# Raw-Bass version of a post-LN attention plus channel-mix layer, hand-synchronised over five engines and software-pipelined across the batch

A Trainium2 kernel in raw Bass, reviewed for correctness before it was run.

## The reference

~~~python
import numpy as np
import jax
import jax.numpy as jnp
def _softmax(x, axis=-1):
    return jax.nn.softmax(x, axis=axis)
def _gelu(x):
    return jax.nn.gelu(x, approximate=True)
def _silu(x):
    return jax.nn.silu(x)
def _sigmoid(x):
    return jax.nn.sigmoid(x)
def _layernorm(x, axis=-1, eps=1e-05):
    m = jnp.mean(x, axis=axis, keepdims=True)
    v = jnp.var(x, axis=axis, keepdims=True)
    return (x - m) / jnp.sqrt(v + eps)
def _scatter_add(tgt, idx, src, axis=0):
    return tgt.at[idx].add(src)
def _segment_sum(src, seg, n):
    return jax.ops.segment_sum(src, seg, n)
kernel_name = 'mk_seq_postln_d1_jaxref_r8_cfdfb7'
def setup_inputs(seed: int=0):
    np.random.seed(seed)
    _w = jnp.asarray
    def _L0_attn_setup():
        import jax, jax.numpy as jnp
        import numpy as np
        B, T, D, H, NT = (2, 256, 128, 16, 7)
        HD = D // H
        TEMP = 0.5
        key = jax.random.key(seed)
        ks = jax.random.split(key, 6)
        x = jax.random.normal(ks[0], (B, T, D), jnp.float32)
        qkv_w = jax.random.normal(ks[1], (3 * D, D), jnp.float32) / np.sqrt(D)
        out_w = jax.random.normal(ks[2], (D, D), jnp.float32) / np.sqrt(D)
        hex_w = jax.random.normal(ks[3], (6, D), jnp.float32) * 0.02
        q6_w = jax.random.normal(ks[4], (6, D), jnp.float32) * 0.02
        tr = np.zeros((NT, 6, 6), dtype=np.float32)
        for i in range(6):
            tr[i] = np.eye(6)
            tr[i, i, i] = -1.0
        tr[6] = -np.eye(6)
        transforms = jnp.asarray(tr)
        transform_weights = jax.random.normal(ks[5], (H, NT), jnp.float32) * 0.01
        hamming_lambda_logit = jnp.asarray(np.log(0.1 / 0.9), jnp.float32)
        scale_logit = jnp.zeros((), jnp.float32)
        sips_alpha = jnp.ones((1,), jnp.float32)
        sips_beta = jnp.full((1,), np.sqrt(HD), jnp.float32)
        return {'x': x, 'qkv_w': qkv_w, 'out_w': out_w, 'hex_w': hex_w, 'hamming_lambda_logit': hamming_lambda_logit, 'q6_w': q6_w, 'transforms': transforms, 'transform_weights': transform_weights, 'scale_logit': scale_logit, 'sips_alpha': sips_alpha, 'sips_beta': sips_beta}
    _L0_attn_in = _L0_attn_setup()
    def _L0_ffn_setup():
        import jax, jax.numpy as jnp
        import numpy as np
        DIM = 128
        def _reference_tuple_inner(x, W_r, W_k, W_v, mu_r, mu_k):
            B, T, C = x.shape
            x_prev = jnp.concatenate([jnp.zeros((B, 1, C), x.dtype), x[:, :-1, :]], axis=1)
            xr = mu_r * x + (1.0 - mu_r) * x_prev
            xk = mu_k * x + (1.0 - mu_k) * x_prev
            r = jax.nn.sigmoid(jnp.einsum('btc,dc->btd', xr, W_r))
            k = jnp.einsum('btc,dc->btd', xk, W_k)
            k_act = jnp.square(jax.nn.relu(k))
            out = r * jnp.einsum('btc,dc->btd', k_act, W_v)
            new_state = x[:, -1, :]
            return (out, new_state)
        key = jax.random.key(seed)
        ks = jax.random.split(key, 6)
        B, T, C = (8, 256, DIM)
        x = jax.random.normal(ks[0], (B, T, C), dtype=jnp.float32)
        s = 1.0 / np.sqrt(C)
        W_r = jax.random.uniform(ks[1], (C, C), jnp.float32, -s, s)
        W_k = jax.random.uniform(ks[2], (C, C), jnp.float32, -s, s)
        W_v = jax.random.uniform(ks[3], (C, C), jnp.float32, -s, s)
        mu_r = jax.random.uniform(ks[4], (C,), jnp.float32)
        mu_k = jax.random.uniform(ks[5], (C,), jnp.float32)
        return {'x': x, 'W_r': W_r, 'W_k': W_k, 'W_v': W_v, 'mu_r': mu_r, 'mu_k': mu_k}
    _L0_ffn_in = _L0_ffn_setup()
    _d = {'L0_attn_x': _L0_attn_in['x'], 'L0_attn_qkv_w': _L0_attn_in['qkv_w'], 'L0_attn_out_w': _L0_attn_in['out_w'], 'L0_attn_hex_w': _L0_attn_in['hex_w'], 'L0_attn_hamming_lambda_logit': _L0_attn_in['hamming_lambda_logit'], 'L0_attn_q6_w': _L0_attn_in['q6_w'], 'L0_attn_transforms': _L0_attn_in['transforms'], 'L0_attn_transform_weights': _L0_attn_in['transform_weights'], 'L0_attn_scale_logit': _L0_attn_in['scale_logit'], 'L0_attn_sips_alpha': _L0_attn_in['sips_alpha'], 'L0_attn_sips_beta': _L0_attn_in['sips_beta'], 'L0_ffn_W_r': _L0_ffn_in['W_r'], 'L0_ffn_W_k': _L0_ffn_in['W_k'], 'L0_ffn_W_v': _L0_ffn_in['W_v'], 'L0_ffn_mu_r': _L0_ffn_in['mu_r'], 'L0_ffn_mu_k': _L0_ffn_in['mu_k']}
    _x0 = _d['L0_attn_x']
    _d['L0_attn_x'] = jax.random.normal(jax.random.fold_in(jax.random.key(seed), 1), (8, 512, 128), dtype=_x0.dtype)
    del _x0
    return _d
def reference(L0_attn_x, L0_attn_qkv_w, L0_attn_out_w, L0_attn_hex_w, L0_attn_hamming_lambda_logit, L0_attn_q6_w, L0_attn_transforms, L0_attn_transform_weights, L0_attn_scale_logit, L0_attn_sips_alpha, L0_attn_sips_beta, L0_ffn_W_r, L0_ffn_W_k, L0_ffn_W_v, L0_ffn_mu_r, L0_ffn_mu_k):
    def _L0_attn_ref(x, qkv_w, out_w, hex_w, hamming_lambda_logit, q6_w, transforms, transform_weights, scale_logit, sips_alpha, sips_beta):
        import jax, jax.numpy as jnp
        import numpy as np
        B, T, D, H, NT = (2, 256, 128, 16, 7)
        HD = D // H
        TEMP = 0.5
        b, t, _ = x.shape
        qkv = (x @ qkv_w.T).reshape(b, t, 3, H, HD)
        q = jnp.transpose(qkv[:, :, 0], (0, 2, 1, 3))
        k = jnp.transpose(qkv[:, :, 1], (0, 2, 1, 3))
        v = jnpp = jnp.transpose(qkv[:, :, 2], (0, 2, 1, 3))
        raw = jnp.einsum('bhid,bhjd->bhij', q, k)
        scores = sips_alpha[0] * jnp.tanh(raw / sips_beta[0])
        soft_bits = jnp.tanh(x @ hex_w.T)
        hamming = jnp.einsum('bid,bjd->bij', soft_bits, soft_bits) / 2.0
        lam = jax.nn.sigmoid(hamming_lambda_logit)
        scores = scores + lam * hamming[:, None, :, :]
        hexc = jnp.tanh(x @ q6_w.T)
        w = jax.nn.softmax(transform_weights / TEMP, axis=-1)
        Mh = jnp.einsum('ht,tde->hde', w, transforms)
        lat = jnp.einsum('bid,hde,bje->bhij', hexc, Mh, hexc) / 6.0
        lat = lat * (jax.nn.sigmoid(scale_logit) * 2.0)
        scores = scores + lat
        causal = jnp.tril(jnp.ones((t, t), bool))
        scores = jnp.where(causal[None, None], scores, -jnp.inf)
        attn = jax.nn.softmax(scores, axis=-1)
        out = jnp.einsum('bhij,bhjd->bhid', attn, v)
        out = jnp.transpose(out, (0, 2, 1, 3)).reshape(b, t, D)
        return out @ out_w.T
    def _L0_ffn_ref(x, W_r, W_k, W_v, mu_r, mu_k):
        import jax, jax.numpy as jnp
        import numpy as np
        DIM = 128
        def _reference_tuple_inner(x, W_r, W_k, W_v, mu_r, mu_k):
            B, T, C = x.shape
            x_prev = jnp.concatenate([jnp.zeros((B, 1, C), x.dtype), x[:, :-1, :]], axis=1)
            xr = mu_r * x + (1.0 - mu_r) * x_prev
            xk = mu_k * x + (1.0 - mu_k) * x_prev
            r = jax.nn.sigmoid(jnp.einsum('btc,dc->btd', xr, W_r))
            k = jnp.einsum('btc,dc->btd', xk, W_k)
            k_act = jnp.square(jax.nn.relu(k))
            out = r * jnp.einsum('btc,dc->btd', k_act, W_v)
            new_state = x[:, -1, :]
            return (out, new_state)
        return _reference_tuple_inner(x, W_r, W_k, W_v, mu_r, mu_k)[0]
    x = L0_attn_x
    x = _layernorm(x + _L0_attn_ref(x, L0_attn_qkv_w, L0_attn_out_w, L0_attn_hex_w, L0_attn_hamming_lambda_logit, L0_attn_q6_w, L0_attn_transforms, L0_attn_transform_weights, L0_attn_scale_logit, L0_attn_sips_alpha, L0_attn_sips_beta), axis=-1)
    x = _layernorm(x + _L0_ffn_ref(x, L0_ffn_W_r, L0_ffn_W_k, L0_ffn_W_v, L0_ffn_mu_r, L0_ffn_mu_k), axis=-1)
    return x
_drawn_inputs = setup_inputs
def setup_inputs(seed=0):
    import zlib
    import numpy as np
    out = dict(_drawn_inputs(seed))
    spreads = {}
    factors = {'L0_attn_hex_w': 42.335,
     'L0_attn_q6_w': 8.0,
     'L0_attn_transforms': 8.0,
     'L0_attn_transform_weights': 27.211,
     'L0_ffn_W_r': 3.172,
     'L0_ffn_mu_r': 6.281}
    for name, (base, spread) in spreads.items():
        noise = np.random.default_rng([zlib.crc32(name.encode()), seed]).standard_normal(out[name].shape)
        drawn = base * np.exp(spread * noise) if base else spread * noise
        out[name] = jnp.asarray(drawn.astype(out[name].dtype))
    for name, factor in factors.items():
        out[name] = (out[name] * factor).astype(out[name].dtype)
    return out
~~~

## The kernel

A first version; none has passed the check yet.

The kernel computes the whole layer for eight batch elements. In each period it runs attention for batch b, prepares batch b+1 and finishes batch b-1. Scores and the Hamming and lattice biases are built from three-level bf16 splits stacked along the contraction dimension, with one bound folded in as extra bias rows instead of a running softmax maximum. A two-bank PSUM ring is shared by the bias units and every side product. Ordering is by counting semaphores, those of the ring with values that a `Ring` helper derives from the static schedule, and batches 1 to 6 run in a loop of two periods per trip.

~~~python
from contextlib import ExitStack
import concourse.bass as bass
from concourse import mybir
from concourse.alu_op_type import AluOpType as ALU
ACT = mybir.ActivationFunctionType
AX = mybir.AxisListType
F32 = mybir.dt.float32
BF16 = mybir.dt.bfloat16
DVE0_TWMAX = 8
DVE0_TW = 10
DVE0_WEIGHTS = 18
DVE0_TWT = 24
DVE0_ABS = 26
DVE0_END = 35
P = 128
LEVELS = 3
LN_EPS = 1e-5
TEMP = 0.5
QUADS = 4
PAIRS_PER_QUAD = 5
PAIRS = QUADS * PAIRS_PER_QUAD
CHUNKS_PER_QUAD = 3
CHUNKS = QUADS * CHUNKS_PER_QUAD
CHUNK_PAIRS = [[0, 1], [2, 3], [4]]
CHUNK_BUFFERS = 4
Q, K, G, J = range(4)
PREP_UNITS = {1: ["xT"], 2: ["q"], 3: ["k"], 4: ["F"], 5: ["v"], 6: ["G"]}
POST_UNITS = {5: ["oT0", "oT1"], 7: ["aT"], 8: ["y"], 11: ["x1T"], 14: ["kk", "rr"], 16: ["kv"]}
ACT_UNITS = {"xT", "q", "k", "F", "kk", "rr"}
def period_uses(post, prep, main=True):
    uses = []
    for t in range(PAIRS):
        uses += [(t, 0), (t, 1)] if main else []
        uses += PREP_UNITS.get(t, []) if prep else []
        uses += POST_UNITS.get(t, []) if post else []
    return uses
class Ring:
    def __init__(self, batches):
        self.last = batches - 1
        self.prologue = period_uses(False, True, False)
        self.first = period_uses(False, True)
        self.steady = period_uses(True, True)
        self.end = period_uses(True, False)
        self.epilogue = period_uses(True, False, False)
        assert all(len(u) % 2 == 0 for u in (self.prologue, self.first, self.steady))
    def uses(self, b):
        if not isinstance(b, int):
            return self.steady
        return {-1: self.prologue, 0: self.first, self.last: self.end,
                self.last + 1: self.epilogue}.get(b, self.steady)
    @staticmethod
    def of(uses, act):
        return sum((u in ACT_UNITS) == act for u in uses)
    def start(self, b, act):
        if isinstance(b, int) and b < 1:
            return 0 if b < 0 else self.of(self.prologue, act)
        if isinstance(b, int) and b > self.last:
            return self.start(self.last, act) + self.of(self.end, act)
        return (b - 1) * self.of(self.steady, act) + self.of(self.prologue + self.first, act)
    def place(self, b, use):
        return self.uses(b).index(use)
    def through(self, b, use):
        act = use in ACT_UNITS
        return self.start(b, act) + self.of(self.uses(b)[:self.place(b, use) + 1], act)
def build(nc, x, qkv_w, out_w, hex_w, lam_logit, q6_w, transforms, transform_weights, scale_logit,
          alpha, beta, w_r, w_k, w_v, mu_r, mu_k, out):
    B, T, D = x.shape
    H, NT = transform_weights.shape
    NB = hex_w.shape[0]
    HD = D // H
    JB = T // P
    assert D == P and H == 4 * QUADS and JB == 4 and B % 2 == 0
    QK_ROWS = LEVELS * LEVELS * HD
    LAT_ROWS = LEVELS * LEVELS * NB
    SHIFT_ROW = 2 * LAT_ROWS
    BIAS_ROWS = SHIFT_ROW + LEVELS
    HEX_J, HEX_I = 32, 96
    NP = HD * 2
    ring = Ring(B)
    with ExitStack() as ctx:
        def sb(name, shape, dt=F32):
            return ctx.enter_context(nc.sbuf_tensor(name, shape, dt))
        def sem(name):
            return ctx.enter_context(nc.semaphore(name))
        raw = ctx.enter_context(nc.psum_tensor("raw", [P, 2, 1024], F32))
        bias = ctx.enter_context(nc.psum_tensor("bias", [P, 2, 512], F32))
        sums = ctx.enter_context(nc.psum_tensor("sums", [P, 2, 512], F32))
        ident = sb("ident", [P, P])
        wqT = sb("wqT", [P, P])
        wkT = sb("wkT", [P, P])
        wvT = sb("wvT", [P, P])
        woT = sb("woT", [P, P])
        w_rT = sb("w_rT", [P, P])
        w_kT = sb("w_kT", [P, P])
        w_vT = sb("w_vT", [P, P])
        w_fT = sb("w_fT", [P, P])
        lat_map = sb("lat_map", [P, P])
        scal = sb("scal", [P, 4])
        tanhs = sb("tanhs", [P, 2])
        cols = sb("cols", [P, 8])
        mu = sb("mu", [P, 2])
        tr_sb = sb("tr_sb", [NT, NB * NB])
        tw = sb("tw", [H, NT])
        tw_max = sb("tw_max", [H, 1])
        tw_exp = sb("tw_exp", [H, NT])
        tw_sum = sb("tw_sum", [H, 1])
        tw_inv = sb("tw_inv", [H, 1])
        twT = sb("twT", [NT, H])
        lat_abs = sb("lat_abs", [NB, H])
        shift_col = sb("shift_col", [P, LEVELS, 1], BF16)
        shift_f = sb("shift_f", [P, 2])
        ones_rows = sb("ones_rows", [LEVELS, T], BF16)
        j_scale = sb("j_scale", [P, 1])
        minus_half = sb("minus_half", [P, JB])
        q_stack = [sb(f"q_stack{n}", [QK_ROWS, H * T], BF16) for n in range(2)]
        k_stack = [sb(f"k_stack{n}", [QK_ROWS, H * T], BF16) for n in range(2)]
        i_stack = [sb(f"i_stack{n}", [BIAS_ROWS, H * T], BF16) for n in range(2)]
        j_stack = [sb(f"j_stack{n}", [BIAS_ROWS, T], BF16) for n in range(2)]
        values = [sb(f"values{n}", [P, JB, H, 32]) for n in range(2)]
        probs = sb("probs", [P, CHUNK_BUFFERS, 4, T])
        w_nat = probs[:, 3, 0:2, :].rearrange("p u (n c) -> p (u n) c", c=P)
        wo_perm = probs[:, 3, 2, 0:P]
        ones = probs[:, 3, 3, :]
        shift_rows = probs[0:H, 2, 0:2, :].rearrange("p u i -> p (u i)").bitcast(BF16)[:, 0:LEVELS * T] \
            .rearrange("p (l i) -> p l i", l=LEVELS)
        x_nat = sb("x_nat", [P, JB, D])
        xT = sb("xT", [P, T])
        feats = sb("feats", [P, T])
        whole = sb("whole", [P, 4, T])
        parts = sb("parts", [P, 4, LEVELS, T], BF16)
        x_res = sb("x_res", [P, JB, D])
        sums_sb = sb("sums_sb", [P, 2, T])
        den_inv = sb("den_inv", [P, 2, JB, H // 2])
        attnT = sb("attnT", [P, T])
        res = sb("res", [P, JB, D])
        bn = sb("bn", [P, JB, 6])
        mean_var = sb("mean_var", [P, JB, 2])
        var_eps = sb("var_eps", [P, JB])
        rstd = sb("rstd", [P, JB])
        x1 = sb("x1", [P, JB, D])
        attn = x1
        x1T = sb("x1T", [P, 1 + T])
        x_diff = sb("x_diff", [P, T])
        gated = x_diff
        xk = sb("xk", [P, T])
        xr = sb("xr", [P, T])
        k_act = sb("k_act", [P, T])
        r_tanh = sb("r_tanh", [P, JB, D])
        final = sb("final", [P, JB, D])
        scratch = nc.dram_tensor("scratch", [4, LEVELS, P, T], BF16, kind="Internal").ap()
        shift_dram = nc.dram_tensor("shift_dram", [LEVELS, H, T], BF16, kind="Internal").ap()
        s_w, s_small, s_ident, s_zero = sem("w_in"), sem("small_in"), sem("ident_made"), sem("zeroed")
        s_wT, s_wT_out = sem("w_transposed"), sem("w_copied")
        s_pool0 = sem("pool_setup")
        s_tanhs, s_twexp = sem("logit_tanhs"), sem("tw_exp_made")
        s_dve0 = sem("dve_setup")
        s_twT, s_lat, s_bound = sem("tw_transposed"), sem("lattice_product"), sem("bound_product")
        s_twT_out, s_lat_out, s_consts = sem("tw_copied"), sem("lattice_copied"), sem("consts_made")
        s_shift_d, s_const_rows = sem("shift_in_dram"), sem("const_rows_in")
        s_setup_psum = sem("setup_psum_read")
        raw_ready = sem("raw_ready")
        tanh_done = sem("tanh_done")
        dve_unit = sem("dve_unit")
        act_unit = sem("act_unit")
        dve_freed = sem("dve_freed")
        act_freed = sem("act_freed")
        exp_done = sem("exp_done")
        mask_done = sem("mask_done")
        pv_done = sem("pv_done")
        sums_read = sem("sums_read")
        x_in = sem("x_in")
        j_ready = sem("j_ready")
        hi_done, mid_done = sem("hi_done"), sem("mid_done")
        rest_done, lo_done = sem("rest_done"), sem("lo_done")
        scr_in = [sem(f"scratch_in{n}") for n in range(4)]
        STACK_DMAS = [LEVELS, LEVELS, LEVELS + LEVELS * LEVELS, 2 * LEVELS]
        stack_in = [sem(f"stack_in{n}") for n in range(4)]
        xres_in = sem("xres_in")
        den_done, attn_done = sem("den_done"), sem("attn_done")
        res_done = sem("res_done")
        bn_done, aggr_done = sem("bn_done"), sem("aggr_done")
        eps_done, rstd_done = sem("eps_done"), sem("rstd_done")
        norm_done = sem("norm_done")
        diff_done = sem("diff_done")
        xk_done, xr_done = sem("xk_done"), sem("xr_done")
        kact_done = sem("kact_done")
        gate_done = sem("gate_done")
        stored = sem("stored")
        passed = sem("passed")
        block = ctx.enter_context(nc.Block())
        def pair_units(t):
            quad, p = divmod(t, PAIRS_PER_QUAD)
            if p < 2:
                return [[(4 * quad + r, 0, 0, T)] for r in (2 * p, 2 * p + 1)]
            if p < 4:
                return [[(4 * quad + r, 1, 0, 3 * P), (4 * quad + r, 3, 3 * P, P)] for r in (2 * p - 4, 2 * p - 3)]
            return [[(4 * quad + r, 2, (r % 2) * 2 * P, 2 * P) for r in (2 * u, 2 * u + 1)] for u in range(2)]
        def chunk_of(t):
            quad, p = divmod(t, PAIRS_PER_QUAD)
            return quad * CHUNKS_PER_QUAD + p // 2
        def last_pair(c):
            quad, i = divmod(c, CHUNKS_PER_QUAD)
            return quad * PAIRS_PER_QUAD + CHUNK_PAIRS[i][-1]
        def pair_probs(t):
            c = chunk_of(t)
            at = (t - (last_pair(c - 1) + 1 if c else 0)) * 2
            return probs[:, c % CHUNK_BUFFERS, at:at + 2, :]
        CHUNK_END = {last_pair(c): c for c in range(CHUNKS)}
        def stand_alone(eng):
            eng.sem_inc(passed, 1)
        @block.sync
        def _(sp):
            sp.dma_start(x_nat[:], x[0].rearrange("(n p) c -> p n c", p=P)).then_inc(x_in, 16)
            sp.dma_start(w_nat[:, 0:3, :], qkv_w.rearrange("(t p) c -> p t c", p=P)).then_inc(s_w, 16)
            for n, w in enumerate((out_w, w_r, w_k, w_v)):
                sp.dma_start(w_nat[:, 3 + n, :], w).then_inc(s_w, 16)
            sp.wait_ge(s_zero, 1)
            sp.dma_start(w_nat[0:NB, 7, :], q6_w).then_inc(s_w, 16)
            sp.dma_start(w_nat[HEX_J:HEX_J + NB, 7, :], hex_w).then_inc(s_w, 16)
            sp.dma_start(w_nat[HEX_I:HEX_I + NB, 7, :], hex_w).then_inc(s_w, 16)
            for n, s in enumerate((lam_logit, scale_logit, alpha, beta)):
                sp.dma_start(scal[:, n:n + 1], s.partition_broadcast(P)).then_inc(s_small, 16)
            sp.dma_start(mu[:, 0:1], mu_r.rearrange("(p a) -> p a", a=1)).then_inc(s_small, 16)
            sp.dma_start(mu[:, 1:2], mu_k.rearrange("(p a) -> p a", a=1)).then_inc(s_small, 16)
            sp.dma_start(tr_sb[:], transforms.rearrange("t d e -> t (d e)")).then_inc(s_small, 16)
            sp.dma_start(tw[:], transform_weights).then_inc(s_small, 16)
            sp.wait_ge(s_consts, 1)
            sp.dma_start(shift_dram.rearrange("l h i -> h l i"), shift_rows).then_inc(s_shift_d, 16)
            sp.wait_ge(s_shift_d, 16)
            for n in range(2):
                sp.dma_start(i_stack[n][SHIFT_ROW:BIAS_ROWS, :],
                             shift_dram.rearrange("l h i -> l (h i)")).then_inc(s_const_rows, 16)
                sp.dma_start(j_stack[n][SHIFT_ROW:BIAS_ROWS, :], ones_rows[:]).then_inc(s_const_rows, 16)
            def stacks(n, par):
                early = isinstance(n, int) and n == 0
                for kind in (Q, K, G, J):
                    sp.wait_ge(lo_done, 4 * n + kind + 1)
                    stand_alone(sp)
                    if not early:
                        sp.wait_ge(stack_in[kind], 16 * STACK_DMAS[kind] * n)
                    sp.dma_start(scratch[kind].rearrange("l p i -> p l i"),
                                 parts[:, kind]).then_inc(scr_in[kind], 16)
                if not (isinstance(n, int) and n < 2):
                    sp.wait_ge(raw_ready, PAIRS * (n - 1))
                    sp.wait_ge(dve_unit, ring.start(n - 1, False))
                for kind in (Q, K, G, J):
                    sp.wait_ge(scr_in[kind], 16 * (n + 1))
                    load_stack(kind, par)
            def load_stack(kind, par):
                ready = stack_in[kind]
                for lk in range(LEVELS):
                    r = lk * LEVELS * HD
                    if kind == Q:
                        sp.dma_start(q_stack[par][r:r + LEVELS * HD, :],
                                     scratch[Q].rearrange("l (d h) i -> (l d) (h i)", h=H)).then_inc(ready, 16)
                    if kind == K:
                        part = scratch[K, lk].rearrange("(d h) i -> d (h i)", h=H)
                        sp.dma_start(k_stack[par][r:r + LEVELS * HD, :],
                                     part.unsqueeze(0).broadcast_to([LEVELS, HD, H * T])).then_inc(ready, 16)
                for lj in range(LEVELS):
                    r = lj * LEVELS * NB
                    if kind == G:
                        lat = scratch[G][:, 0:NB * H, :].rearrange("l (e h) i -> l e (h i)", h=H)
                        sp.dma_start(i_stack[par][r:r + LEVELS * NB, :], lat).then_inc(ready, 16)
                        for li in range(LEVELS):
                            at = LAT_ROWS + r + li * NB
                            ham = scratch[G, li, HEX_I:HEX_I + NB, :].unsqueeze(1).broadcast_to([NB, H, T])
                            sp.dma_start(i_stack[par][at:at + NB, :].rearrange("e (h i) -> e h i", h=H),
                                         ham).then_inc(ready, 16)
                    if kind == J:
                        for at, row in ((r, 0), (LAT_ROWS + r, HEX_J)):
                            part = scratch[J, lj, row:row + NB, :]
                            sp.dma_start(j_stack[par][at:at + LEVELS * NB, :],
                                         part.unsqueeze(0).broadcast_to([LEVELS, NB, T])).then_inc(ready, 16)
            def period(b, par, post, prep):
                if post:
                    sp.wait_ge(dve_freed, ring.start(b, False))
                    stand_alone(sp)
                    sp.dma_start(x_res[:], x[b - 1].rearrange("(n p) c -> p n c", p=P)).then_inc(xres_in, 16)
                if prep:
                    stacks(b + 1, 1 - par)
                if post:
                    store(b - 1)
            def store(n):
                sp.wait_ge(norm_done, 2 * JB * (n + 1))
                stand_alone(sp)
                sp.dma_start(out[n].rearrange("(n p) c -> p n c", p=P), final[:]).then_inc(stored, 16)
                sp.wait_ge(stored, 16 * (n + 1))
                stand_alone(sp)
            stacks(0, 0)
            period(0, 0, False, True)
            with sp.Fori(1, B - 2, 2) as i:
                period(i, 1, True, True)
                period(i + 1, 0, True, True)
            period(B - 1, 1, True, False)
            sp.wait_ge(dve_freed, ring.start(B - 1, False) + ring.of(ring.end, False))
            sp.dma_start(x_res[:], x[B - 1].rearrange("(n p) c -> p n c", p=P)).then_inc(xres_in, 16)
            store(B - 1)
        @block.tensor
        def _(pe):
            def mm(o, lhsT, rhs, start=True, stop=True, **kw):
                return nc.tensor.matmul(o, lhsT, rhs, start=start, stop=stop, **kw)
            pe.wait_ge(s_ident, 1)
            pe.wait_ge(s_w, 16 * 8)
            pe.wait_ge(s_small, 16 * 8)
            pe.wait_ge(s_zero, 2)
            for n in range(8):
                src = wo_perm if n == 3 else w_nat[:, n, :]
                last = nc.tensor.transpose(raw[:, 0, n * P:(n + 1) * P], src, ident[:])
            last.then_inc(s_wT, 1)
            pe.wait_ge(s_dve0, DVE0_TW)
            nc.tensor.transpose(raw[0:NT, 1, 0:H], tw[:], ident[0:H, 0:H]).then_inc(s_twT, 1)
            pe.wait_ge(s_dve0, DVE0_TWT)
            for e in range(NB):
                last = mm(raw[0:NB, 1, 512 + e * H:512 + (e + 1) * H],
                          tr_sb[:].rearrange("t (d e) -> t d e", e=NB)[:, :, e], twT[:])
            last.then_inc(s_lat, 1)
            pe.wait_ge(s_dve0, DVE0_ABS)
            mm(raw[:, 1, 0:H], ones[0:NB, 0:P], lat_abs[:]).then_inc(s_bound, 1)
            def slot(b, use):
                n = ring.place(b, use)
                if n >= 2:
                    before = ring.uses(b)[n - 2]
                    pe.wait_ge(act_freed if before in ACT_UNITS else dve_freed, ring.through(b, before))
                elif not (isinstance(b, int) and b < 0):
                    pe.wait_ge(dve_freed, ring.start(b, False) - 1 + n)
                return bias[:, n % 2, :]
            def scores(b, par, t):
                if t == 0:
                    pe.wait_ge(stack_in[Q], 16 * STACK_DMAS[Q] * (b + 1))
                    pe.wait_ge(stack_in[K], 16 * STACK_DMAS[K] * (b + 1))
                if isinstance(b, int) and b == 0 and t < 2:
                    pe.wait_ge(s_dve0, DVE0_END)
                else:
                    pe.wait_ge(tanh_done, PAIRS * b + t - 1)
                for u, bank in enumerate(pair_units(t)):
                    for h, jb, at, n in bank:
                        last = mm(raw[:, t % 2, 512 * u + at:512 * u + at + n],
                                  k_stack[par][:, h * T + jb * P:h * T + (jb + 1) * P],
                                  q_stack[par][:, h * T + jb * P:(h + 1) * T])
                last.then_inc(raw_ready, 1)
            def biases(b, par, t):
                if t == 0:
                    pe.wait_ge(stack_in[G], 16 * STACK_DMAS[G] * (b + 1))
                    pe.wait_ge(stack_in[J], 16 * STACK_DMAS[J] * (b + 1))
                for u, bank in enumerate(pair_units(t)):
                    o = slot(b, (t, u))
                    for h, jb, at, n in bank:
                        last = mm(o[:, at:at + n], j_stack[par][:, jb * P:(jb + 1) * P],
                                  i_stack[par][:, h * T + jb * P:(h + 1) * T])
                    last.then_inc(dve_unit, 1)
            def weighted(b, par, c):
                quad, i = divmod(c, CHUNKS_PER_QUAD)
                k, s = divmod(quad, 2)
                pe.wait_ge(mask_done, CHUNKS * b + c + 1)
                if c == 0:
                    pe.wait_ge(dve_freed, ring.through(b - 1, "v"))
                if c in (0, CHUNKS // 2) and not (isinstance(b, int) and b == 0):
                    pe.wait_ge(sums_read, 2 * b - 1 + k)
                buf = probs[:, c % CHUNK_BUFFERS]
                blocks = {0: [(0, 0, T)], 1: [(1, 0, 3 * P), (3, 3 * P, P)], 2: [(2, None, 2 * P)]}[i]
                for jb, at, n in blocks:
                    for r in range(4):
                        rhs = buf[:, r, at:at + n] if at is not None else \
                            buf[:, r // 2, (r % 2) * n:(r % 2 + 1) * n]
                        last = mm(sums[32 * r:32 * r + 32, k, jb * P:T],
                                  values[par][:, jb, 4 * quad + r, :], rhs,
                                  start=(s == 0 and i == 0), stop=(s == 1 and i == 2), skip_group_check=True)
                last.then_inc(pv_done, 1)
            def four(o, lhsT, rhs):
                for n in range(JB):
                    last = mm(o[:, n * P:(n + 1) * P], lhsT[:, n * P:(n + 1) * P], rhs)
                return last
            def four_transposes(o, src):
                for n in range(JB):
                    last = nc.tensor.transpose(o[:, n * P:(n + 1) * P], src(n), ident[:])
                return last
            def side(b, use):
                nx, pv = b + 1, b - 1
                o = slot(b, use)
                done = act_unit if use in ACT_UNITS else dve_unit
                if use == "xT":
                    pe.wait_ge(x_in, 16 * (nx + 1))
                    last = four_transposes(o, lambda n: x_nat[:, n, :])
                elif use in ("q", "k"):
                    pe.wait_ge(act_freed, ring.through(b, "xT"))
                    last = mm(o, wqT[:] if use == "q" else wkT[:], xT[:])
                elif use == "F":
                    last = mm(o, w_fT[:], xT[:])
                elif use == "v":
                    last = four(o, xT, wvT[:])
                elif use == "G":
                    pe.wait_ge(act_freed, ring.through(b, "F"))
                    last = mm(o, lat_map[:], feats[:])
                elif use in ("oT0", "oT1"):
                    k = int(use[-1])
                    pe.wait_ge(sums_read, 2 * pv + 1 + k)
                    last = four_transposes(o, lambda n: sums_sb[:, k, n * P:(n + 1) * P])
                elif use == "aT":
                    pe.wait_ge(dve_freed, ring.through(b, "oT1"))
                    last = four_transposes(o, lambda n: attn[:, n, :])
                elif use == "y":
                    pe.wait_ge(dve_freed, ring.through(b, "aT"))
                    last = four(o, attnT, woT[:])
                elif use == "x1T":
                    pe.wait_ge(norm_done, 2 * JB * pv + JB)
                    last = four_transposes(o, lambda n: x1[:, n, :])
                elif use == "kk":
                    pe.wait_ge(xk_done, pv + 1)
                    last = mm(o, w_kT[:], xk[:])
                elif use == "rr":
                    pe.wait_ge(xr_done, pv + 1)
                    last = four(o, xr, w_rT[:])
                elif use == "kv":
                    pe.wait_ge(kact_done, pv + 1)
                    last = four(o, k_act, w_vT[:])
                last.then_inc(done, 1)
            def period(b, par, post, prep):
                for t in range(PAIRS):
                    if t + 1 < PAIRS:
                        scores(b, par, t + 1)
                    elif prep:
                        scores(b + 1, 1 - par, 0)
                    biases(b, par, t)
                    for use in (PREP_UNITS.get(t, []) if prep else []) + (POST_UNITS.get(t, []) if post else []):
                        side(b, use)
                    c = CHUNK_END.get(t)
                    if c is not None and c >= 2:
                        weighted(b, par, c - 2)
                    elif c is not None and post:
                        weighted(b - 1, 1 - par, CHUNKS - 2 + c)
            pe.wait_ge(s_dve0, DVE0_WEIGHTS)
            for use in ring.prologue:
                side(-1, use)
            pe.wait_ge(s_const_rows, 16 * 4)
            scores(0, 0, 0)
            period(0, 0, False, True)
            with pe.Fori(1, B - 2, 2) as i:
                period(i, 1, True, True)
                period(i + 1, 0, True, True)
            period(B - 1, 1, True, False)
            for c in (CHUNKS - 2, CHUNKS - 1):
                weighted(B - 1, 1, c)
            for t in sorted(POST_UNITS):
                for use in POST_UNITS[t]:
                    side(B, use)
        @block.scalar
        def _(act):
            act.wait_ge(s_small, 16 * 8)
            nc.scalar.activation(tanhs[:], scal[:, 0:2], ACT.Tanh, scale=0.5).then_inc(s_tanhs, 1)
            act.wait_ge(s_dve0, DVE0_TWMAX)
            nc.scalar.activation(tw_exp[:], tw[:], ACT.Exp, bias=tw_max[:], scale=1.0 / TEMP,
                                 accum_out=tw_sum[:]).then_inc(s_twexp, 1)
            def tanh(b, t):
                c = chunk_of(t)
                act.wait_ge(raw_ready, PAIRS * b + t + 1)
                if t == 0 or chunk_of(t - 1) != c:
                    if not (isinstance(b, int) and b == 0 and c < CHUNK_BUFFERS):
                        act.wait_ge(pv_done, CHUNKS * b + c - CHUNK_BUFFERS + 1)
                nc.scalar.activation(pair_probs(t), raw[:, t % 2, :].rearrange("p (u i) -> p u i", u=2),
                                     ACT.Tanh).then_inc(tanh_done, 1)
            def exp(b, c):
                act.wait_ge(dve_freed, ring.through(b, (last_pair(c), 1)))
                buf = probs[:, c % CHUNK_BUFFERS, 0:2 * len(CHUNK_PAIRS[c % CHUNKS_PER_QUAD]), :]
                nc.scalar.activation(buf, buf, ACT.Exp).then_inc(exp_done, 1)
            def side(b, use):
                nx, pv = b + 1, b - 1
                early = isinstance(b, int) and b < 0
                o = bias[:, ring.place(b, use) % 2, :]
                act.wait_ge(act_unit, ring.through(b, use))
                if use == "xT":
                    ins = nc.scalar.activation(xT[:], o, ACT.Copy)
                elif use in ("q", "k"):
                    kind = Q if use == "q" else K
                    if early:
                        act.wait_ge(s_dve0, DVE0_END)
                    else:
                        act.wait_ge(lo_done, 4 * (nx - 1) + kind + 1)
                    ins = nc.scalar.activation(whole[:, kind, :], o, ACT.Copy,
                                               scale=cols[:, 2:3] if use == "q" else 1.0)
                elif use == "F":
                    if not early:
                        act.wait_ge(j_ready, nx)
                    ins = nc.scalar.activation(feats[:], o, ACT.Tanh)
                elif use == "kk":
                    ins = nc.scalar.activation(k_act[:], o, ACT.Relu)
                elif use == "rr":
                    ins = nc.scalar.activation(r_tanh[:].rearrange("p n c -> p (n c)"), o, ACT.Tanh, scale=0.5)
                ins.then_inc(act_freed, 1)
            def period(b, par, post, prep):
                if prep:
                    act.wait_ge(act_unit, ring.through(b - 1, "xT"))
                    act.dma_start(x_nat[:], x[b + 1].rearrange("(n p) c -> p n c", p=P)).then_inc(x_in, 16)
                for t in range(PAIRS):
                    tanh(b, t)
                    for use in (PREP_UNITS.get(t - 1, []) if prep else []) + \
                            (POST_UNITS.get(t - 1, []) if post else []):
                        if use in ACT_UNITS:
                            side(b, use)
                    c = CHUNK_END.get(t)
                    if c is not None and c >= 1:
                        exp(b, c - 1)
                    elif c is not None and post:
                        exp(b - 1, CHUNKS - 1)
            for use in ring.prologue:
                if use in ACT_UNITS:
                    side(-1, use)
            period(0, 0, False, True)
            with act.Fori(1, B - 2, 2) as i:
                period(i, 1, True, True)
                period(i + 1, 0, True, True)
            period(B - 1, 1, True, False)
            exp(B - 1, CHUNKS - 1)
            for t in sorted(POST_UNITS):
                for use in POST_UNITS[t]:
                    if use in ACT_UNITS:
                        side(B, use)
        @block.gpsimd
        def _(pool):
            nc.gpsimd.memset(ident[:], 0.0).then_inc(s_pool0, 1)
            pool.wait_ge(s_pool0, 1)
            nc.gpsimd.affine_select(out=ident[:], in_=ident[:], compare_op=ALU.not_equal, fill=1.0, base=0,
                                    pattern=[[-1, P]], channel_multiplier=1).then_inc(s_ident, 1)
            for n in range(2):
                nc.gpsimd.memset(values[n][:], 0.0).then_inc(s_pool0, 1)
            pool.wait_ge(s_pool0, 3)
            for n in range(2):
                for s in range(2):
                    v = values[n][:].rearrange("p j (k s r) m -> p (j k) s r m", k=2, s=2)
                    nc.gpsimd.memset(v[:, :, s, :, NP * s + HD], 1.0).then_inc(s_pool0, 1)
            def mask(b, c):
                buf = probs[:, c % CHUNK_BUFFERS]
                i = c % CHUNKS_PER_QUAD
                blocks = {0: [buf[:, :, 0:P]], 1: [buf[:, :, 0:P], buf[:, :, 3 * P:T]],
                          2: [buf[:, 0:2, :].rearrange("p u (r i) -> p (u r) i", r=2)[:, :, 0:P]]}[i]
                pool.wait_ge(exp_done, CHUNKS * b + c + 1)
                stand_alone(pool)
                for v in blocks:
                    last = nc.gpsimd.affine_select(out=v, in_=v, compare_op=ALU.is_ge, fill=0.0, base=0,
                                                   pattern=[[0, 4], [1, P]], channel_multiplier=-1)
                last.then_inc(mask_done, 1)
            def rest(n, kind):
                pool.wait_ge(hi_done, 4 * n + kind + 1)
                w = whole[:, kind, :]
                nc.gpsimd.tensor_tensor(w, w, parts[:, kind, 0, :], ALU.subtract).then_inc(rest_done, 1)
            def lo(n, kind):
                pool.wait_ge(mid_done, 4 * n + kind + 1)
                nc.gpsimd.tensor_tensor(parts[:, kind, 2, :], whole[:, kind, :], parts[:, kind, 1, :],
                                        ALU.subtract).then_inc(lo_done, 1)
            def inv_std(n, which):
                m = 2 * n + which
                pool.wait_ge(aggr_done, JB * (m + 1))
                stand_alone(pool)
                nc.gpsimd.tensor_scalar(var_eps[:], mean_var[:, :, 1], LN_EPS, None, ALU.add).then_inc(eps_done, 1)
                pool.wait_ge(eps_done, m + 1)
                nc.gpsimd.tensor_tensor(rstd[:], var_eps[:], minus_half[:], ALU.pow).then_inc(rstd_done, 1)
            def difference(n):
                pool.wait_ge(dve_freed, ring.through(n + 1, "x1T"))
                nc.gpsimd.tensor_tensor(x_diff[:], x1T[:, 1:1 + T], x1T[:, 0:T], ALU.subtract).then_inc(diff_done, 1)
            def square(n):
                pool.wait_ge(act_freed, ring.through(n + 1, "kk"))
                nc.gpsimd.tensor_tensor(k_act[:], k_act[:], k_act[:], ALU.mult).then_inc(kact_done, 1)
            PREP = {4: [(rest, Q)], 5: [(rest, K)], 6: [(lo, Q)], 7: [(rest, G), (lo, K), (rest, J)],
                    9: [(lo, G), (lo, J)]}
            POST = {9: [(inv_std, 0)], 12: [(difference,)], 15: [(square,)], 17: [(inv_std, 1)]}
            def period(b, par, post, prep):
                for t in range(PAIRS):
                    c = CHUNK_END.get(t)
                    if c is not None and c >= 1:
                        mask(b, c - 1)
                    elif c is not None and post:
                        mask(b - 1, CHUNKS - 1)
                    for stage, *a in PREP.get(t, []) if prep else []:
                        stage(b + 1, *a)
                    for stage, *a in POST.get(t, []) if post else []:
                        stage(b - 1, *a)
            for t in sorted(PREP):
                for stage, *a in PREP[t]:
                    stage(0, *a)
            period(0, 0, False, True)
            with pool.Fori(1, B - 2, 2) as i:
                period(i, 1, True, True)
                period(i + 1, 0, True, True)
            period(B - 1, 1, True, False)
            mask(B - 1, CHUNKS - 1)
            for t in sorted(POST):
                for stage, *a in POST[t]:
                    stage(B - 1, *a)
        @block.vector
        def _(dve):
            made = [0]
            def link(ins):
                made[0] += 1
                ins.then_inc(s_dve0, 1)
                dve.wait_ge(s_dve0, made[0])
            def mark(value):
                assert made[0] == value, (made[0], value)
            v = nc.vector
            v.memset(w_nat[:, 7, :], 0.0).then_inc(s_zero, 1)
            link(v.memset(ones, 1.0))
            link(v.memset(minus_half[:], -0.5))
            link(v.memset(x1T[:, 0:1], 0.0))
            link(v.memset(lat_map[:], 0.0))
            link(v.memset(j_scale[:], 1.0))
            link(v.memset(ones_rows[:], 1.0))
            dve.wait_ge(s_small, 16 * 8)
            link(v.tensor_reduce(tw_sum[:], tw[:], AX.X, ALU.max))
            link(v.tensor_scalar(tw_max[:], tw_sum[:], -1.0 / TEMP, None, ALU.mult))
            mark(DVE0_TWMAX)
            dve.wait_ge(s_w, 16 * 8)
            for k in range(2):
                for s in range(2):
                    src = w_nat[:, 3, :].rearrange("p (k s r d) -> p k s r d", k=2, s=2, r=4)[:, k, s]
                    dst = wo_perm.rearrange("p (k r s d) -> p k r s d", k=2, s=2, r=4)[:, k, :, s]
                    last = v.tensor_copy(dst, src)
            last.then_inc(s_zero, 1)
            dve.wait_ge(s_twexp, 1)
            link(v.reciprocal(tw_inv[:], tw_sum[:]))
            link(v.tensor_scalar(tw[:], tw_exp[:], tw_inv[:], None, ALU.mult))
            mark(DVE0_TW)
            dve.wait_ge(s_wT, 1)
            for n, w in enumerate((wqT, wkT, wvT, woT, w_rT, w_kT, w_vT, w_fT)):
                src = raw[:, 0, n * P:(n + 1) * P]
                if n < 2:
                    link(v.tensor_copy(w[:].rearrange("p (d h) -> p d h", h=H),
                                       src.rearrange("p (h d) -> p d h", h=H)))
                else:
                    link(v.tensor_copy(w[:], src))
            mark(DVE0_WEIGHTS)
            dve.wait_ge(s_tanhs, 1)
            link(v.tensor_scalar(cols[:, 0:1], tanhs[:, 0:1], 0.25, 0.25, ALU.mult, ALU.add))
            link(v.tensor_scalar(cols[:, 1:2], tanhs[:, 1:2], 1.0 / NB, 1.0 / NB, ALU.mult, ALU.add))
            link(v.reciprocal(cols[:, 2:3], scal[:, 3:4]))
            link(v.tensor_copy(j_scale[HEX_J:HEX_J + NB, :], cols[HEX_J:HEX_J + NB, 0:1]))
            dve.wait_ge(s_ident, 1)
            link(v.tensor_copy(lat_map[HEX_I:P, HEX_I:P], ident[HEX_I:P, HEX_I:P]))
            dve.wait_ge(s_twT, 1)
            link(v.tensor_copy(twT[:], raw[0:NT, 1, 0:H]))
            mark(DVE0_TWT)
            dve.wait_ge(s_lat, 1)
            link(v.tensor_scalar(lat_map[0:NB, 0:NB * H], raw[0:NB, 1, 512:512 + NB * H], cols[0:NB, 1:2], None,
                                 ALU.mult))
            link(v.tensor_reduce(lat_abs[:], lat_map[0:NB, 0:NB * H].rearrange("d (e h) -> d h e", h=H), AX.X,
                                 ALU.add, apply_absolute_value=True))
            mark(DVE0_ABS)
            link(v.scalar_tensor_tensor(out=cols[:, 3:4], in0=scal[:, 2:3], scalar=-1.0, in1=scal[:, 2:3],
                                        op0=ALU.mult, op1=ALU.max))
            link(v.scalar_tensor_tensor(out=cols[:, 4:5], in0=cols[:, 0:1], scalar=float(NB), in1=cols[:, 3:4],
                                        op0=ALU.mult, op1=ALU.add))
            dve.wait_ge(s_bound, 1)
            link(v.tensor_reduce(cols[:, 5:6], raw[:, 1, 0:H], AX.X, ALU.max))
            link(v.scalar_tensor_tensor(out=cols[:, 6:7], in0=cols[:, 4:5], scalar=-1.0, in1=cols[:, 5:6],
                                        op0=ALU.mult, op1=ALU.subtract))
            link(v.tensor_copy(shift_col[:, 0], cols[:, 6:7]))
            link(v.tensor_tensor(shift_f[:, 0:1], cols[:, 6:7], shift_col[:, 0], ALU.subtract))
            link(v.tensor_copy(shift_col[:, 1], shift_f[:, 0:1]))
            link(v.tensor_tensor(shift_f[:, 1:2], shift_f[:, 0:1], shift_col[:, 1], ALU.subtract))
            link(v.tensor_copy(shift_col[:, 2], shift_f[:, 1:2]))
            for l in range(LEVELS):
                last = v.tensor_scalar(shift_rows[:, l, :], ones[0:H, :], shift_col[0:H, l], None, ALU.mult)
            last.then_inc(s_consts, 1)
            mark(DVE0_END)
            def main(b, t):
                dve.wait_ge(tanh_done, PAIRS * b + t + 1)
                for u in range(2):
                    dve.wait_ge(dve_unit, ring.through(b, (t, u)))
                    o = pair_probs(t)[:, u, :]
                    v.scalar_tensor_tensor(out=o, in0=o, scalar=scal[:, 2:3],
                                           in1=bias[:, ring.place(b, (t, u)) % 2, :], op0=ALU.mult,
                                           op1=ALU.add).then_inc(dve_freed, 1)
            def unit(b, use):
                dve.wait_ge(dve_unit, ring.through(b, use))
                return bias[:, ring.place(b, use) % 2, :]
            def hi(n, kind):
                if kind in (Q, K):
                    dve.wait_ge(act_freed, ring.through(n - 1, "qk"[kind]))
                elif kind == G:
                    dve.wait_ge(dve_freed, ring.through(n - 1, "G"))
                else:
                    dve.wait_ge(j_ready, n + 1)
                if not (isinstance(n, int) and n == 0):
                    dve.wait_ge(scr_in[kind], 16 * n)
                v.tensor_copy(parts[:, kind, 0, :], whole[:, kind, :]).then_inc(hi_done, 1)
            def mid(n, kind):
                dve.wait_ge(rest_done, 4 * n + kind + 1)
                v.tensor_copy(parts[:, kind, 1, :], whole[:, kind, :]).then_inc(mid_done, 1)
            def values_in(n, par):
                o = unit(n - 1, "v")
                if isinstance(n, int) and n < 2:
                    dve.wait_ge(s_pool0, 3 + 4)
                else:
                    dve.wait_ge(pv_done, CHUNKS * (n - 1))
                for s in range(2):
                    dst = values[par][:].rearrange("p j (k s r) m -> p (j k) s r m", k=2, s=2)
                    src = o.rearrange("p (j s r d) -> p j s r d", s=2, r=4, d=HD)
                    last = v.tensor_copy(dst[:, :, s, :, NP * s:NP * s + HD], src[:, :, s])
                last.then_inc(dve_freed, 1)
            def features(n):
                o = unit(n - 1, "G")
                if not (isinstance(n, int) and n == 0):
                    dve.wait_ge(lo_done, 4 * n)
                v.tensor_copy(whole[:, G, :], o).then_inc(dve_freed, 1)
                dve.wait_ge(act_freed, ring.through(n - 1, "F"))
                v.tensor_scalar(whole[:, J, :], feats[:], j_scale[:], None, ALU.mult).then_inc(j_ready, 1)
            def sums_out(n):
                dve.wait_ge(pv_done, CHUNKS * (n + 1))
                for k in range(2):
                    v.tensor_copy(sums_sb[:, k, :], sums[:, k, :]).then_inc(sums_read, 1)
            def normalise(n, k):
                o = unit(n + 1, f"oT{k}").rearrange("p (n q m) -> p n q m", n=JB, m=NP)
                v.reciprocal(den_inv[:, k], o[:, :, :, HD]).then_inc(den_done, 1)
                dve.wait_ge(den_done, 2 * n + k + 1)
                dst = attn[:].rearrange("p n (k q d) -> p n k q d", k=2, d=HD)[:, :, k]
                v.tensor_tensor(dst, o[:, :, :, 0:HD],
                                den_inv[:, k].unsqueeze(3).broadcast_to([P, JB, H // 2, HD]),
                                ALU.mult).then_inc(dve_freed, 1)
            def attn_out(n):
                v.tensor_copy(attnT[:], unit(n + 1, "aT")).then_inc(dve_freed, 1)
            def stats(m):
                for blk in range(JB):
                    v.bn_stats(bn[:, blk, :], res[:, blk, :]).then_inc(bn_done, 1)
                dve.wait_ge(bn_done, JB * (m + 1))
                stand_alone(dve)
                for blk in range(JB):
                    v.bn_aggr(mean_var[:, blk, :], bn[:, blk, :]).then_inc(aggr_done, 1)
            def residual(n):
                o = unit(n + 1, "y").rearrange("p (n c) -> p n c", n=JB)
                dve.wait_ge(xres_in, 16 * (n + 1))
                v.tensor_tensor(res[:], o, x_res[:], ALU.add).then_inc(dve_freed, 1)
                dve.wait_ge(dve_freed, ring.through(n + 1, "y"))
                stats(2 * n)
            def norm(n, which):
                dve.wait_ge(rstd_done, 2 * n + which + 1)
                dst = x1 if which == 0 else final
                for blk in range(JB):
                    v.tensor_scalar(dst[:, blk, :], res[:, blk, :], mean_var[:, blk, 0:1], rstd[:, blk:blk + 1],
                                    ALU.subtract, ALU.mult).then_inc(norm_done, 1)
            def x1_out(n):
                v.tensor_copy(x1T[:, 1:1 + T], unit(n + 1, "x1T")).then_inc(dve_freed, 1)
            def mix(n):
                dve.wait_ge(diff_done, n + 1)
                for dst, col, done in ((xk, 1, xk_done), (xr, 0, xr_done)):
                    v.scalar_tensor_tensor(out=dst[:], in0=x_diff[:], scalar=mu[:, col:col + 1],
                                           in1=x1T[:, 0:T], op0=ALU.mult, op1=ALU.add).then_inc(done, 1)
            def gate(n):
                o = unit(n + 1, "kv").rearrange("p (n c) -> p n c", n=JB)
                dve.wait_ge(act_freed, ring.through(n + 1, "rr"))
                v.scalar_tensor_tensor(out=gated[:].rearrange("p (n c) -> p n c", n=JB), in0=r_tanh[:], scalar=1.0, in1=o, op0=ALU.add,
                                       op1=ALU.mult).then_inc(dve_freed, 1)
                dve.wait_ge(dve_freed, ring.through(n + 1, "kv"))
                v.scalar_tensor_tensor(out=res[:], in0=gated[:].rearrange("p (n c) -> p n c", n=JB), scalar=0.5, in1=x1[:], op0=ALU.mult,
                                       op1=ALU.add).then_inc(gate_done, 1)
                dve.wait_ge(gate_done, n + 1)
                stats(2 * n + 1)
            PREP = {4: [(hi, Q)], 5: [(hi, K)], 6: [(features,), (mid, Q)], 7: [(hi, G), (mid, K), (hi, J)],
                    9: [(mid, G), (mid, J)]}
            POST = {4: [(sums_out,)], 5: [(normalise, 0), (normalise, 1)], 7: [(attn_out,)], 8: [(residual,)],
                    10: [(norm, 0)], 11: [(x1_out,)], 13: [(mix,)], 16: [(gate,)], 18: [(norm, 1)]}
            def period(b, par, post, prep):
                for t in range(PAIRS):
                    main(b, t)
                    if prep and t == 5:
                        values_in(b + 1, 1 - par)
                    for stage, *a in PREP.get(t, []) if prep else []:
                        stage(b + 1, *a)
                    for stage, *a in POST.get(t, []) if post else []:
                        stage(b - 1, *a)
            for t in sorted(PREP):
                if t == 5:
                    values_in(0, 0)
                for stage, *a in PREP[t]:
                    stage(0, *a)
            period(0, 0, False, True)
            with dve.Fori(1, B - 2, 2) as i:
                period(i, 1, True, True)
                period(i + 1, 0, True, True)
            period(B - 1, 1, True, False)
            for t in sorted(POST):
                for stage, *a in POST[t]:
                    stage(B - 1, *a)
INPUTS = ["L0_attn_x", "L0_attn_qkv_w", "L0_attn_out_w", "L0_attn_hex_w", "L0_attn_hamming_lambda_logit",
          "L0_attn_q6_w", "L0_attn_transforms", "L0_attn_transform_weights", "L0_attn_scale_logit",
          "L0_attn_sips_alpha", "L0_attn_sips_beta", "L0_ffn_W_r", "L0_ffn_W_k", "L0_ffn_W_v", "L0_ffn_mu_r",
          "L0_ffn_mu_k"]
def kernel(**inputs):
    import numpy as np
    import concourse.bacc as bacc
    from concourse import mybir as types
    from concourse.bass_utils import run_bass_kernel_spmd
    nc = bacc.Bacc("TRN2", target_bir_lowering=False, num_devices=1)
    arrays, args = {}, []
    for name in INPUTS:
        a = np.ascontiguousarray(inputs[name])
        a = a.reshape(a.shape or (1,))
        arrays[f"in_{name}"] = a
        args.append(nc.dram_tensor(f"in_{name}", a.shape, types.dt.from_np(a.dtype), kind="ExternalInput").ap())
    shape = inputs["L0_attn_x"].shape
    out = nc.dram_tensor("out", shape, types.dt.float32, kind="ExternalOutput").ap()
    build(nc, *args, out)
    return run_bass_kernel_spmd(nc, [arrays], core_ids=[0]).results[0]["out"]
~~~

## The check

The check is the build for the chip, then a run in the instruction-level simulator with its race detector on. The run must end, and the outputs must be finite and agree with the reference within bounds. The ways it can end:

A. it passes
B. a data race: two accesses to the same memory (SBUF, PSUM or DRAM) that nothing orders, a PSUM bank conflict among them
C. a semaphore race: a wait that different increments can meet, or an increment or clear that is not ordered with a wait and can change what the wait sees
D. deadlock or hang: instructions wait on each other for ever, whether the build finds the cycle, the simulator stops, or the run times out
E. NaN or inf turns up in an output or on the way
F. wrong values: finite, but they differ from the reference by more than the check allows
G. a read of memory that was never written or still holds another tile's data, or an access out of bounds
H. the build refuses the kernel: no space, an operand or instruction that the hardware rules do not allow, or a check of the builder such as low-precision accumulation
I. the chip stops the program with an error

## The review, before the run

**Least trusted place: `Ring` values with a register batch.** `uses(b)` returns `steady` for any non-integer, so `through(b - 1, …)` on the first trip (i = 1) describes period 0 as if it had post units.
- `weighted`, `ring.through(b - 1, "v")`: the value is six too low, because post adds oT0, oT1, aT, y, x1T and kv. The order still holds. `mask_done` follows `exp_done`, and that exp waited for `dve_freed` through `(b, (1, 1))`, which DVE reaches after `values_in`.
- ACT, `ring.through(b - 1, "xT")`: 3 instead of 5. In period 0 ACT itself already waited for 5 in `side(0, "xT")`, so `x_nat` is free.
- `exp(b - 1, CHUNKS - 1)`: `(19, 1)` is last in both lists, so the value is exact.

**Ring counts.** Prologue has 6 uses, first 46, steady 54, all even, so bank parity carries over. DVE frees v, oT0, oT1, G, aT, y, x1T, kv in PE's issue order. ACT frees xT, q, k, F, kk, rr in order. The last two uses before every period belong to DVE, as `start(b, False) - 1 + n` assumes.

**PSUM.** `raw` takes 4 banks, `bias` 2 and `sums` 2, eight in all. `scores(t)` waits for tanh t-2 on the same half. `sums[:, k]` is rewritten only after `sums_read` reaches 2b-1+k. `start` falls on the jb = 0 matmul, which covers all 512 columns of its quadrant. Setup reads of `raw` end before `DVE0_END`.

**Stacks and scratch.** The DMA counts 3, 3, 12 and 6 match `STACK_DMAS`. A scratch rewrite waits for all earlier stack loads. A stack rewrite waits for `raw_ready` 20(n-1) and `dve_unit` at `start(n-1)`, so both readers of batch n-2 are done. `parts` is guarded by `scr_in`.

**Probabilities.** Four chunk buffers and twelve chunks keep the index aligned across batches. `pv_done` at 12b+c-3 is exactly the previous user of the buffer. The weights, `ones` and `shift_rows` kept in buffers 2 and 3 are consumed before `s_const_rows`, which PE awaits before its first scores.

**Aliases.** For `attn = x1`, `attn_out` waits for PE's aT before `norm` writes. For `gated = x_diff`, the next `difference` waits for the next x1T, which follows `gate`. `final` has no direct wait in `norm`, but SP awaits `stored` before the next `x_res` load, and `residual` needs that load.

**Same-engine reads.** Setup is linked through `s_dve0`, and the marks 8, 10, 18, 24, 26 and 35 add up. Normalise, stats and gate each wait for their own producer. `gate` reads `x1` after PE's x1T hand-back.

**Deadlock.** Tight points close: at t = 4 PE needs `sums_out`, which needs only chunk 11 from t = 3; at t = 5 oT1 needs `values_in`; at t = 16 kv needs the square of t = 15. SP issues stack loads before the store wait. `Fori(1, 6, 2)` makes three trips.

**Layout.** The (d h) order of q and k, the (k r s d) order of `wo_perm` and the normalised columns agree. The mask keeps query ≥ key. All 111 bias rows and 32 value columns are written.

**Numerics.** The shift bounds every score, so exp is at most 1. With these factors the bound is moderate and the denominators stay well above underflow. Three bf16 levels keep about fp32 accuracy.

**Build.** SBUF comes to about 210,100 bytes per partition. The Trainium skill's page on SBUF leaves about 208 KiB (212,992 bytes) after the descriptor scratch, so it fits narrowly. Residual doubts:
- DMAs whose source is [3, 8, 8192] and destination [24, 8192]. The destination stays flat, so no later dimension steps partitions.
- `ALU.pow` on GpSimd.
- The bf16 pointer scalar in `shift_rows`, which the skill's page on DVE scalar operands reports as exact on trn2.

**Semaphore sharing.** `passed` has several incrementers but no waiter. `x_in` is raised from two queues, but each load follows the consumption of the one before.

Chances: A 0.62, B 0.09, C 0.04, D 0.05, E 0.02, F 0.06, G 0.03, H 0.08, I 0.01.

Forecast: A

## The result

The version passed the check.

## Why

The pass shows that build, simulator, race detector and comparison all accept this version. No earlier try and no run with a part left out is shown, so the reasons below come from the code and every slip is "not run".

**Register batches in `Ring`.** `uses(b)` returns `self.steady` whenever `b` is not an integer. Three calls look one period back: `through(b - 1, "v")`, `through(b - 1, "xT")` and `exp(b - 1, CHUNKS - 1)`.
- At i = 1 the formula gives `start` for period 0 as -48 + 44 = -4 for DVE units, where the true value is 2. The "v" wait is therefore six too low.
- Order still holds by another path. `weighted` first waits for `mask_done`. The mask waits for `exp_done`, and that exp waits for `dve_freed` through `(b, (1, 1))`. DVE reaches that point only after `values_in` of the previous period.
- The "xT" wait is 3 instead of 5, but ACT itself waited for 5 in period 0.
- The exp wait is exact: -4 + 48 = 44 and 2 + 42 = 44.
- PE has a second cover: before `weighted` at t = 4 its bias slots have already waited for `dve_freed` from `ring.start(b, False) - 1` upwards, 43 at i = 1, where the true count through that v is 15.
- Slip: dropping the `mask_done` wait would therefore not race on `values`; it would leave PE's read of chunk 0 in `probs` unordered with the mask, a race.

**The two-bank ring.** Use n waits for use n - 2 to be handed back. The first two uses of a period wait for `ring.start(b, False) - 1 + n`. That is right only because the last two uses of every preceding period belong to DVE: v and G in the prologue, `(19, 0)` and `(19, 1)` elsewhere. An ACT unit placed last would make the wait count the wrong engine.

**Chunk buffers.** `c % CHUNK_BUFFERS` ignores the batch and works because 12 is a multiple of 4. The wait `CHUNKS * b + c - CHUNK_BUFFERS + 1` is then exactly the count of the buffer's last reader. Five buffers would break the index at every batch boundary.

**Accumulation in `sums`.** Two quads share each bank and quadrant. Only `start=(s == 0 and i == 0)` opens the group, and its jb = 0 matmul covers all 512 columns. The Trainium skill's page on PSUM says a first-matmul flag clears the written bits of the whole bank in each quadrant written. With `start=(i == 0)` the second quad would overwrite the first quad's sums, and with zeros, since its `values` columns for those rows are zero. The accumulation itself would raise no error, but zero denominators would reach `v.reciprocal` in `normalise`, so inf or NaN is the likely sign.

**Shared DMA semaphores.** `stack_in[kind]` counts 3, 3, 12 or 6 transfers per batch. Before rewriting scratch, SP waits for `16 * STACK_DMAS[kind] * n`, so one batch's loads have all landed before the next batch's start. Early completions of one batch cannot stand in for the other's.

**Output buffer.** `norm` writes `final` without a wait on the store. SP waits for `stored` before the next `x_res` load, and `residual` needs that load. Moving the `x_res` load to another queue would remove the order.

**Numerics.** The lattice part of the bound is at most 8, the tanh part 1 and the Hamming part 0.3. Exponents thus lie roughly between -18.6 and 0, and exp(-18.6) is about 8e-9, far above underflow. The bf16 splits keep three levels.

The evidence does not settle how near the result came to the error bounds, nor whether other inputs or shapes pass.

## On a chip

A simulator pass leaves open the run time, and whether `ALU.pow` on GpSimd and the table-driven `Tanh` and `Exp` come out as accurate on a chip as in the simulator. The ordering rests on the code, since the paths traced run through semaphores and engine program order and not through timing; for the rest nothing is shown, as no chip run appears above.

## The review in hindsight

The forecast was right. The deciding step was treating `uses(b)` as wrong for the first loop trip, working out by how much ("six too low", "3 instead of 5"), and then finding for each low wait another chain that already gives the order. Stopping at the low count would have pointed to B; trusting the helper would have skipped the riskiest place.

The `final` buffer was handled the same way: the missing direct wait was named and then closed through `stored`, the next `x_res` load and `residual`.

Two places were thinner than they should have been. "With these factors the bound is moderate" gives no number, although the factors in the reference allow one: about 9.3 at most. For the shared `stack_in` semaphores the review gave the totals and the wait before the scratch rewrite, but did not draw the conclusion: that wait keeps two batches' transfers from overlapping on one semaphore, which closes the partial-completion danger.

## What to carry to other kernels

When semaphore targets come from a formula over a schedule, evaluate it by hand at the first loop trip and at the last integer period, where the schedule differs from the steady one. A target that is too low need not be a fault, since another wait may already give the same order, so trace that chain before deciding. Engine program order carries an earlier wait forward to that engine's later instructions; it does not show that an earlier instruction's writes have landed. Where several DMAs share one semaphore, check both that the wait is for the full total and that the next group cannot start before that total is reached.
